# A change to a kernel

A Trainium2 kernel in Tile. Each change is traced through the code before it is run; then its result is given, and at the end why.

## The inputs

From the reference program:

~~~python
kernel_name = 'mk_seq_preln_d1_jaxref_r4_f6ece6'
~~~

The reference program's inputs, by name, type and shape:

~~~text
L0_attn_x: float32 [2, 2048, 256]
L0_attn_W1q: float32 [256, 256]
L0_attn_b1q: float32 [256]
L0_attn_W2q: float32 [256, 256]
L0_attn_b2q: float32 [256]
L0_attn_W1k: float32 [256, 256]
L0_attn_b1k: float32 [256]
L0_attn_W2k: float32 [256, 256]
L0_attn_b2k: float32 [256]
L0_attn_W1v: float32 [256, 256]
L0_attn_b1v: float32 [256]
L0_attn_W2v: float32 [256, 256]
L0_attn_b2v: float32 [256]
L0_attn_ln_w: float32 [256]
L0_attn_ln_b: float32 [256]
L0_ffn_tile_sigs: float32 [8, 32]
L0_ffn_W: float32 [8, 256, 256]
L0_ffn_b: float32 [8, 256]
~~~

## The kernel

This version passes the check below. Lines that stand in the diff are not repeated here, as marked.

~~~python
from contextlib import ExitStack
import numpy as np
import concourse.bass as bass
import concourse.tile as tile
from concourse import mybir
from concourse.bass import ds
from concourse._compat import with_exitstack
F32 = mybir.dt.float32
FR = mybir.dt.float32r
I32 = mybir.dt.int32
AF = mybir.ActivationFunctionType
ALU = mybir.AluOpType
AX = mybir.AxisListType
PSUM = bass.MemoryType.PSUM
DRAM = bass.MemoryType.DRAM
P = 128
B, T, D = 2, 2048, 256
NT = T // P
NE = 8
# ... lines 20 to 36 stand in the diff
    pool = ctx.enter_context(tc.tile_pool(name="pool", bufs=1))
    ps = ctx.enter_context(tc.tile_pool(name="ps", bufs=5, space=PSUM))
    pso = ctx.enter_context(tc.tile_pool(name="pso", bufs=2, space=PSUM))
    pss = ctx.enter_context(tc.tile_pool(name="pss", bufs=1, space=PSUM))
    dram = ctx.enter_context(tc.tile_pool(name="dram", bufs=1, space=DRAM))
    ncnt = [0]
    def t_(shape, dt, tag, bufs=1, pl=None):
        ncnt[0] += 1
        return (pl or pool).tile(shape, dt, tag=tag, name=f"{tag}_{ncnt[0]}", bufs=bufs)
    def mm_ps():
        return t_([P, 512], F32, "mm", 5, ps)
    def split(hi_eng, lo_eng, src, hi, lo):
        if hi_eng is nc.scalar:
            nc.scalar.copy(hi, src)
# ... lines 51 to 89 stand in the diff
    def stats(src, mv):
# ... lines 91 to 321 stand in the diff
        nc.vector.tensor_scalar(s2, sg, 0.0, None, op0=ALU.is_lt)
        nc.vector.tensor_tensor(s1, s1, s2, op=ALU.subtract)
        pm = mm_ps()
        for t in range(NT):
            nc.tensor.matmul(pm[:, t * NE : (t + 1) * NE], pe_t[t // GT][:, (t % GT) * P : (t % GT + 1) * P], s1, start=True, stop=True)
        W_ = NT * NE
        sc = t_([P, NT, NE], F32, "sc")
        nc.vector.tensor_copy(sc, pm[:, :W_].rearrange("p (t e) -> p t e", e=NE))
        mx = t_([P, NT], F32, "mx")
        nc.vector.tensor_reduce(mx, sc, axis=AX.X, op=ALU.max)
        eq = t_([P, NT, NE], F32, "eq")
        nc.vector.tensor_tensor(eq, sc, mx.unsqueeze(2).to_broadcast([P, NT, NE]), op=ALU.is_ge)
        ie = cs[:, C_IE : C_IE + NE]
        nc.vector.tensor_tensor(eq, eq, ie.unsqueeze(1).to_broadcast([P, NT, NE]), op=ALU.mult)
        mi = t_([P, NT], F32, "mi")
        nc.vector.tensor_reduce(mi, eq, axis=AX.X, op=ALU.min)
        oh = t_([P, NT, NE], F32, "oh")
        nc.vector.tensor_tensor(
            oh, mi.unsqueeze(2).to_broadcast([P, NT, NE]), ie.unsqueeze(1).to_broadcast([P, NT, NE]), op=ALU.is_equal
        )
        ix = t_([P, NT], F32, "ix")
# ... lines 343 to 366 stand in the diff
            pb = t_([P, n, NE], F32, "r_pb")
            rks = t_([P, n, NE], F32, "r_rks")
            ohs = t_([P, n, NE], F32, "r_ohs")
            i = 0
            while i < n:
                j = i
                while j + 1 < n and sgm[j + 1][1] == sgm[j][1] + 1:
                    j += 1
                a, w = sgm[i][1], j + 1 - i
                nc.vector.tensor_copy(pa[:, i : i + w, :], rk[:, 1, a : a + w, :])
                nc.vector.tensor_tensor(
                    rks[:, i : i + w, :], rk[:, 0, a : a + w, :], rk[:, 1, a : a + w, :], op=ALU.subtract
                )
                nc.vector.tensor_copy(ohs[:, i : i + w, :], oh[:, a : a + w, :])
                i = j + 1
            st = 1
            while st < n:
                nc.vector.tensor_copy(pb[:, :st, :], pa[:, :st, :])
                nc.vector.tensor_tensor(pb[:, st:, :], pa[:, st:, :], pa[:, : n - st, :], op=ALU.add)
                pa, pb = pb, pa
                st *= 2
            cnt = pa[:, n - 1, :]
            gt = t_([P, NE, n], F32, "r_gt")
            nc.vector.tensor_tensor(
                gt,
                cnt.unsqueeze(2).to_broadcast([P, NE, n]),
                cs[:, C_MT : C_MT + n].unsqueeze(1).to_broadcast([P, NE, n]),
                op=ALU.is_gt,
            )
            nbk = t_([P, NE], F32, "r_nbk")
            nc.vector.tensor_reduce(nbk, gt, axis=AX.X, op=ALU.add)
            ea = t_([P, NE], F32, "r_ea")
            eb = t_([P, NE], F32, "r_eb")
            nc.vector.tensor_copy(ea, nbk)
            for st in (1, 2, 4):
                nc.vector.tensor_copy(eb[:, :st], ea[:, :st])
                nc.vector.tensor_tensor(eb[:, st:], ea[:, st:], ea[:, : NE - st], op=ALU.add)
                ea, eb = eb, ea
            nc.vector.tensor_tensor(eb, ea, nbk, op=ALU.subtract)
            nc.vector.tensor_tensor(rks, rks, pa, op=ALU.add)
            nc.vector.scalar_tensor_tensor(
                rks, eb.unsqueeze(1).to_broadcast([P, n, NE]), float(P), rks, op0=ALU.mult, op1=ALU.add
            )
            nc.vector.tensor_tensor(rks, rks, ohs, op=ALU.mult)
            sf = t_([P, n], F32, "r_sf")
# ... lines 412 to 418 stand in the diff
                ea[0:1, :].unsqueeze(1).to_broadcast([1, nb, NE]),
                cs[0:1, C_BI : C_BI + nb].unsqueeze(2).to_broadcast([1, nb, NE]),
                op=ALU.is_le,
            )
            be = t_([1, nb], F32, "r_be")
            nc.vector.tensor_reduce(be, le, axis=AX.X, op=ALU.add)
# ... lines 425 to 476 stand in the diff
                oob_is_err=False,
# ... lines 478 to 519 stand in the diff
    "0x1.47ae140000000p-7", "0x1.7089340000000p-8", "0x1.9e7c660000000p-9", "0x1.d22a500000000p-10",
    "0x1.0624dc0000000p-10", "0x1.26d4280000000p-11", "0x1.4b96c00000000p-12", "0x1.74eea60000000p-13",
]
def _consts():
    c = np.zeros((P, C_W), np.float32)
    c[:, C_ID : C_ID + P] = np.eye(P)
    i = np.arange(P)
    c[:, C_MASK : C_MASK + P] = i[:, None] <= i[None, :]
    c[:, C_TRI : C_TRI + P] = i[:, None] < i[None, :]
# ... lines 529 to 534 stand in the diff
    ang = np.arange(T, dtype=np.float32)[:, None] * div
    pe = np.zeros((T, NPOS), np.float32)
    pe[:, 0::2] = np.sin(ang)
    pe[:, 1::2] = np.cos(ang)
    return c, rowid, np.ascontiguousarray(pe.T)
def kernel(**inputs):
    import concourse.bacc as _bacc
    from concourse.bass_utils import run_bass_kernel_spmd as _run
    a = {k: np.asarray(v) for k, v in inputs.items()}
    L = lambda n: a["L0_attn_" + n]
    cst, rowid, peT = _consts()
    arrays = {
        "x": L("x").reshape(B * T, D),
        "wmlp": np.stack([L("W1q"), L("W1k"), L("W1v"), L("W2q"), L("W2k"), L("W2v")]),
        "bcol": np.stack([L(n).reshape(2, P) for n in ("b1q", "b1k", "b1v", "b2q", "b2k")]).reshape(10, P).T,
        "brow": np.stack([L("b2v"), L("ln_w"), L("ln_b")]),
        "sigT": a["L0_ffn_tile_sigs"].T,
        "peT": peT,
        "wffn": a["L0_ffn_W"].transpose(0, 2, 1),
        "bffn": a["L0_ffn_b"],
        "cst": cst,
        "rowid": rowid,
    }
    arrays = {k: np.ascontiguousarray(v) for k, v in arrays.items()}
    nc = _bacc.Bacc("TRN2", target_bir_lowering=False, num_devices=1)
    args = [
        nc.dram_tensor(k, v.shape, mybir.dt.from_np(v.dtype), kind="ExternalInput").ap() for k, v in arrays.items()
    ]
    args.append(nc.dram_tensor("out", (B * T, D), F32, kind="ExternalOutput").ap())
    with tile.TileContext(nc) as tc:
        tile_kernel(tc, *args)
    r = _run(nc, [arrays], core_ids=[0])
    return r.results[0]["out"].reshape(B, T, D)
~~~

## The check

Each version is built for the chip and then run in the instruction-level simulator with its race detector on. The run must end, and the outputs must be finite and agree with the reference within bounds. A version can fail by a data race, a semaphore race, a deadlock, NaN or inf, wrong values, a read of memory that it has not written, or a refusal by the build. The simulator fills memory that was never written with NaN and refuses most reads of bytes that still belong to an earlier tile. Tile gives a tile its slot at its first write; tiles of one tag take their slots in the order in which the code first writes them, while other ready work may be reordered; a deadlock over slots is found when the kernel is built.

## Change 1, to the kernel above

~~~diff
--- before.py
+++ after.py
@@ -20,17 +20,20 @@
 NPOS = 32
 GT = 4
 GW = GT * P
+NG = B * T // GW
+GB = NG // B
+FAHEAD, FSTART = 3, 6
 EPS = 1e-5
 SCALE = 1.0 / float(np.sqrt(np.float32(256 * 512)))
 RW = 516
 OOB = 1 << 20
 SEGMENTS = [
-    [(0, t) for t in range(NT)],
-    [(1, t) for t in range(NT)],
+    [(0, t) for t in range(NT)] + [(1, t) for t in range(NT // 2)],
+    [(1, t) for t in range(NT // 2, NT)],
 ]
 NBLK = [len(s) + NE - 1 for s in SEGMENTS]
-C_ID, C_MASK, C_TRI, C_ONE, C_IE, C_MT, C_BI = 0, 128, 256, 384, 512, 520, 552
-C_W = C_BI + 40
+C_ID, C_MASK, C_TRI, C_ONE, C_IE, C_MT, C_BI, C_PI = 0, 128, 256, 384, 512, 520, 552, 592
+C_W = C_PI + NE - 1
 @with_exitstack
 def tile_kernel(ctx: ExitStack, tc: tile.TileContext, x, wmlp, bcol, brow, sigT, peT, wffn, bffn, cst, rowid, out):
     nc = tc.nc
@@ -51,39 +54,38 @@
         else:
             hi_eng.tensor_copy(hi, src)
         lo_eng.tensor_tensor(lo, src, hi, op=ALU.subtract)
-    x_tiles = {}
-    xflat = x
-    def load_x(g, per_chunk=False):
-        xt = t_([P, GT, D], F32, "x", 2)
-        src = xflat[g * GW : (g + 1) * GW, :].rearrange("(c p) d -> p c d", p=P)
-        if per_chunk:
-            for c in range(GT):
-                nc.sync.dma_start(xt[:, c, :], src[:, c, :])
-        else:
-            nc.sync.dma_start(xt, src)
-        x_tiles[g] = xt
-    load_x(0, True)
+    half = t_([P, 1], F32, "half")
+    nc.gpsimd.memset(half, -0.5)
+    warm = t_([P, 1], F32, "warm")
+    nc.scalar.activation(warm, half, AF.Gelu)
     cs = t_([P, C_W], F32, "cs")
-    nc.scalar.dma_start(cs, cst)
     ident = cs[:, C_ID : C_ID + P]
     maskT = cs[:, C_MASK : C_MASK + P]
     bc = t_([P, 10], F32, "bc")
-    nc.scalar.dma_start(bc, bcol)
-    half = t_([P, 1], F32, "half")
-    nc.gpsimd.memset(half, -0.5)
-    wh, wl = {}, {}
-    def load_w(m, eng_dma):
-        st = t_([P, 2, D], F32, "y", 3)
-        eng_dma.dma_start(st, wmlp[m].rearrange("(k p) n -> p k n", p=P))
-        h = t_([P, 2, D], FR, f"wh{m}")
-        l = t_([P, 2, D], FR, f"wl{m}")
-        split(nc.scalar, nc.vector, st, h, l)
-        wh[m], wl[m] = h, l
     rows_bc = t_([P, 3, D], F32, "rbc")
     bvc, lnw, lnb = rows_bc[:, 0, :], rows_bc[:, 1, :], rows_bc[:, 2, :]
+    now = [0]
+    due = {}
+    def later(n, f, *a):
+        due.setdefault(now[0] + n, []).append((f, a))
+    def slot(f, *a):
+        for g_, b_ in due.pop(now[0], []):
+            g_(*b_)
+        f(*a)
+        now[0] += 1
+    def idle():
+        pass
+    wst, wh, wl = {}, {}, {}
+    def load_w(m, eng):
+        wst[m] = t_([P, 2, D], F32, "y", 3)
+        eng.dma_start(wst[m], wmlp[m].rearrange("(k p) n -> p k n", p=P))
+    def split_w(m):
+        wh[m] = t_([P, 2, D], FR, f"wh{m}")
+        wl[m] = t_([P, 2, D], FR, f"wl{m}")
+        split(nc.scalar, nc.vector, wst[m], wh[m], wl[m])
     def rstd_of(mv, n):
-        r = t_([P, n], F32, f"rstd{n}", 3)
-        v = t_([P, n], F32, f"veps{n}", 3)
+        r = t_([P, n], F32, f"rstd{n}", 4)
+        v = t_([P, n], F32, f"veps{n}", 4)
         nc.vector.tensor_scalar_add(v, mv[:, :, 1], EPS)
         nc.gpsimd.tensor_tensor(r, v, half.to_broadcast([P, n]), op=ALU.pow)
         return r
@@ -91,231 +93,241 @@
         st = t_([P, 6], F32, "bst", 3)
         nc.vector.bn_stats(st, src)
         nc.vector.bn_aggr(mv, st)
-    xTs, xbs = {}, {}
-    def ln1(g, fine=False):
-        xt = x_tiles[g]
-        pT = [mm_ps() for _ in range(2)]
-        mv = t_([P, GT, 2], F32, "mv1", 2)
-        if fine:
-            rs = []
-            for c in range(GT):
-                stats(xt[:, c, :], mv[:, c, :])
-                rs.append(rstd_of(mv[:, c : c + 1, :], 1)[:, 0:1])
-        else:
-            for c in range(GT):
-                stats(xt[:, c, :], mv[:, c, :])
-            r4 = rstd_of(mv, GT)
-            rs = [r4[:, c : c + 1] for c in range(GT)]
-        for c in range(GT):
-            xn = t_([P, D], F32, "xn", 2)
-            nc.vector.tensor_scalar(xn, xt[:, c, :], mv[:, c, 0:1], rs[c], op0=ALU.subtract, op1=ALU.mult)
-            for k in range(2):
-                nc.tensor.transpose(pT[k][:, c * P : (c + 1) * P], xn[:, k * P : (k + 1) * P], ident)
-        xh, xl = [], []
-        for k in range(2):
-            h = t_([P, GW], FR, "xh", 3)
-            l = t_([P, GW], FR, "xl", 3)
-            split(nc.scalar, nc.vector, pT[k], h, l)
-            xh.append(h)
-            xl.append(l)
-        xTs[g] = (xh, xl)
-    def xb_of(g):
-        xt = x_tiles.pop(g)
-        xb = []
-        for c in range(GT):
-            b_ = t_([P, D], F32, "xb", 6)
-            nc.gpsimd.tensor_tensor(b_, xt[:, c, :], lnb, op=ALU.add)
-            xb.append(b_)
-        xbs[g] = xb
-    def mm6(po, lh, ll, rh, rl, first=True, last=True):
+    def mm6(po, lh, ll, rh, rl):
         seq = [(lh[0], rh[0]), (lh[1], rh[1]), (ll[0], rh[0]), (ll[1], rh[1]), (lh[0], rl[0]), (lh[1], rl[1])]
         for i, (a, b_) in enumerate(seq):
-            nc.tensor.matmul(po, a, b_, start=first and i == 0, stop=last and i == 5)
-    def layer1(g, m):
-        xh, xl = xTs[g]
-        hh, hl = [], []
-        for o in range(2):
-            pm = mm_ps()
-            osl = slice(o * P, (o + 1) * P)
-            mm6(pm, [wh[m][:, k, osl] for k in range(2)], [wl[m][:, k, osl] for k in range(2)], xh, xl)
-            h32 = t_([P, GW], F32, "f32", 4)
-            nc.scalar.activation(h32, pm, AF.Gelu, bias=bc[:, 2 * m + o : 2 * m + o + 1])
-            h = t_([P, GW], FR, "hh", 4)
-            l = t_([P, GW], FR, "hl", 4)
-            split(nc.vector, nc.gpsimd, h32, h, l)
-            hh.append(h)
-            hl.append(l)
-        return hh, hl
-    def layer2T(m, hh, hl, tag):
-        res = []
-        for o in range(2):
-            pm = mm_ps()
-            osl = slice(o * P, (o + 1) * P)
-            mm6(pm, [wh[m][:, k, osl] for k in range(2)], [wl[m][:, k, osl] for k in range(2)], hh, hl)
-            r = t_([P, GW], F32, tag, 2)
-            nc.scalar.activation(r, pm, AF.Identity, bias=bc[:, 2 * m + o : 2 * m + o + 1])
-            res.append(r)
-        return res
-    state = {}
-    def mlp(g):
-        hh, hl = layer1(g, 1)
-        k32 = layer2T(4, hh, hl, "k32")
-        hh, hl = layer1(g, 0)
-        q32 = layer2T(3, hh, hl, "q32")
-        qh, ql = [], []
+            nc.tensor.matmul(po, a, b_, start=i == 0, stop=i == 5)
+    G = [dict() for _ in range(NG)]
+    def load_x(g, per_chunk=False):
+        xt = t_([P, GT, D], F32, "x", 2)
+        src = x[g * GW : (g + 1) * GW, :].rearrange("(c p) d -> p c d", p=P)
+        if per_chunk:
+            for c in range(GT):
+                nc.sync.dma_start(xt[:, c, :], src[:, c, :])
+        else:
+            nc.sync.dma_start(xt, src)
+        G[g]["x"] = xt
+        G[g]["mv"] = t_([P, GT, 2], F32, "mv1", 2)
+        G[g]["r"] = [None] * GT
+        G[g]["xn"] = [None] * GT
+        G[g]["xb"] = [None] * GT
+    def ln1_stats(g, c, own=False):
+        d = G[g]
+        stats(d["x"][:, c, :], d["mv"][:, c, :])
+        if own:
+            d["r"][c] = rstd_of(d["mv"][:, c : c + 1, :], 1)[:, 0:1]
+    def ln1_rstd(g):
+        r4 = rstd_of(G[g]["mv"], GT)
+        G[g]["r"] = [r4[:, c : c + 1] for c in range(GT)]
+    def ln1_norm(g, c):
+        d = G[g]
+        d["xn"][c] = t_([P, D], F32, "xn", 4)
+        nc.vector.tensor_scalar(
+            d["xn"][c], d["x"][:, c, :], d["mv"][:, c, 0:1], d["r"][c], op0=ALU.subtract, op1=ALU.mult
+        )
+    def xb_of(g, c):
+        d = G[g]
+        d["xb"][c] = t_([P, D], F32, "xb", 6)
+        nc.gpsimd.tensor_tensor(d["xb"][c], d["x"][:, c, :], lnb, op=ALU.add)
+    def u_X(g, chunks=range(GT)):
+        d = G[g]
+        if "pT" not in d:
+            d["pT"] = [mm_ps() for _ in range(2)]
+        for c in chunks:
+            for k in range(2):
+                nc.tensor.transpose(d["pT"][k][:, c * P : (c + 1) * P], d["xn"][c][:, k * P : (k + 1) * P], ident)
+        if chunks[-1] == GT - 1:
+            d["xh"], d["xl"] = [], []
+            for k in range(2):
+                h = t_([P, GW], FR, "xh", 2)
+                l = t_([P, GW], FR, "xl", 2)
+                nc.scalar.copy(h, d["pT"][k])
+                d["xh"].append(h)
+                d["xl"].append(l)
+            later(1, X_lo, g)
+    def X_lo(g):
+        d = G[g]
         for k in range(2):
-            h = t_([P, GW], FR, "qh", 3)
-            l = t_([P, GW], FR, "ql", 3)
-            split(nc.vector, nc.vector, q32[k], h, l)
-            qh.append(h)
-            ql.append(l)
-        kth, ktl = [], []
-        for cp in range(2):
-            pm = mm_ps()
-            for j in range(2):
-                c = cp * 2 + j
-                for k in range(2):
-                    nc.tensor.transpose(pm[:, j * D + k * P : j * D + (k + 1) * P], k32[k][:, c * P : (c + 1) * P], ident)
-            h = t_([P, 2, D], FR, "kth", 3)
-            l = t_([P, 2, D], FR, "ktl", 3)
-            split(nc.scalar, nc.vector, pm.rearrange("p (j d) -> p j d", j=2), h, l)
-            for j in range(2):
-                kth.append(h[:, j, :])
-                ktl.append(l[:, j, :])
+            nc.vector.tensor_tensor(d["xl"][k], d["pT"][k], d["xh"][k], op=ALU.subtract)
+    def u_L1(g, m, o):
+        d = G[g]
+        pm = mm_ps()
+        osl = slice(o * P, (o + 1) * P)
+        mm6(pm, [wh[m][:, k, osl] for k in range(2)], [wl[m][:, k, osl] for k in range(2)], d["xh"], d["xl"])
+        h = t_([P, GW], FR, "hh", 4)
+        l = t_([P, GW], FR, "hl", 4)
+        h32 = t_([P, GW], F32, "f32", 4)
+        b1 = bc[:, 2 * m + o : 2 * m + o + 1]
+        nc.scalar.activation(h, pm, AF.Gelu, bias=b1)
+        nc.scalar.activation(h32, pm, AF.Gelu, bias=b1)
+        d.setdefault(("hh", m), []).append(h)
+        d.setdefault(("hl", m), []).append(l)
+        later(1, lambda: nc.vector.tensor_tensor(l, h32, h, op=ALU.subtract))
+    def u_L2(g, m, o):
+        d = G[g]
+        pm = mm_ps()
+        osl = slice(o * P, (o + 1) * P)
+        mm6(
+            pm,
+            [wh[m][:, k, osl] for k in range(2)],
+            [wl[m][:, k, osl] for k in range(2)],
+            d[("hh", m - 3)],
+            d[("hl", m - 3)],
+        )
+        r = t_([P, GW], F32, "q32" if m == 3 else "k32", 4 if m == 3 else 2)
+        nc.scalar.activation(r, pm, AF.Identity, bias=bc[:, 2 * m + o : 2 * m + o + 1])
+        d.setdefault("q" if m == 3 else "k", []).append(r)
+    def u_KT(g, cp):
+        d = G[g]
+        pm = mm_ps()
+        for j in range(2):
+            c = cp * 2 + j
+            for k in range(2):
+                nc.tensor.transpose(pm[:, j * D + k * P : j * D + (k + 1) * P], d["k"][k][:, c * P : (c + 1) * P], ident)
+        t32 = t_([P, 2, D], F32, "kt", 4)
+        nc.scalar.copy(t32, pm.rearrange("p (j d) -> p j d", j=2))
+        d.setdefault("kt", []).extend([t32[:, 0, :], t32[:, 1, :]])
+    def u_SC(g):
+        d = G[g]
         pm = mm_ps()
         for c in range(GT):
             csl = slice(c * P, (c + 1) * P)
             for k in range(2):
-                nc.tensor.matmul(pm[:, csl], k32[k][:, csl], q32[k][:, csl], start=k == 0, stop=k == 1)
-        s32 = t_([P, GT, P], F32, "f32", 4)
-        nc.vector.tensor_tensor(
-            s32, pm.rearrange("p (c i) -> p c i", c=GT), maskT.unsqueeze(1).to_broadcast([P, GT, P]), op=ALU.mult
-        )
-        sh = t_([P, GT, P], FR, "sh", 2)
-        sl = t_([P, GT, P], FR, "sl", 2)
-        split(nc.scalar, nc.gpsimd, s32, sh, sl)
-        hh, hl = layer1(g, 2)
-        vh, vl = [], []
-        for cp in range(2):
-            pm = mm_ps()
-            for j in range(2):
-                c = cp * 2 + j
-                csl = slice(c * P, (c + 1) * P)
-                mm6(
-                    pm[:, j * D : (j + 1) * D],
-                    [hh[k][:, csl] for k in range(2)],
-                    [hl[k][:, csl] for k in range(2)],
-                    [wh[5][:, k, :] for k in range(2)],
-                    [wl[5][:, k, :] for k in range(2)],
-                )
-            v32 = t_([P, 2, D], F32, "f32", 4)
-            nc.vector.scalar_tensor_tensor(
-                v32,
+                nc.tensor.matmul(pm[:, csl], d["k"][k][:, csl], d["q"][k][:, csl], start=k == 0, stop=k == 1)
+        s32 = t_([P, GT, P], F32, "s32", 2)
+        d["s"] = s32
+        later(
+            1,
+            lambda: nc.vector.tensor_tensor(
+                s32, pm.rearrange("p (c i) -> p c i", c=GT), maskT.unsqueeze(1).to_broadcast([P, GT, P]), op=ALU.mult
+            ),
+        )
+    def u_V(g, cp):
+        d = G[g]
+        pm = mm_ps()
+        for j in range(2):
+            csl = slice((cp * 2 + j) * P, (cp * 2 + j + 1) * P)
+            mm6(
+                pm[:, j * D : (j + 1) * D],
+                [d[("hh", 2)][k][:, csl] for k in range(2)],
+                [d[("hl", 2)][k][:, csl] for k in range(2)],
+                [wh[5][:, k, :] for k in range(2)],
+                [wl[5][:, k, :] for k in range(2)],
+            )
+        t32 = t_([P, 2, D], F32, "v32", 4)
+        d.setdefault("v", []).extend([t32[:, 0, :], t32[:, 1, :]])
+        later(
+            1,
+            lambda: nc.vector.scalar_tensor_tensor(
+                t32,
                 pm.rearrange("p (j d) -> p j d", j=2),
                 SCALE,
                 bvc.unsqueeze(1).to_broadcast([P, 2, D]),
                 op0=ALU.mult,
                 op1=ALU.add,
-            )
-            h = t_([P, 2, D], FR, "vh", 3)
-            l = t_([P, 2, D], FR, "vl", 3)
-            split(nc.scalar, nc.gpsimd, v32, h, l)
-            for j in range(2):
-                vh.append(h[:, j, :])
-                vl.append(l[:, j, :])
-        return dict(qh=qh, ql=ql, kth=kth, ktl=ktl, sh=sh, sl=sl, vh=vh, vl=vl)
-    def attn_chunk(g, c, m):
-        t = (g % 4) * GT + c
+            ),
+        )
+    state = {}
+    def u_PV(g, c):
+        d = G[g]
+        t = (g % GB) * GT + c
+        po = t_([P, D], F32, "po", 2, pso)
         csl = slice(c * P, (c + 1) * P)
-        po = t_([P, D], F32, "po", 2, pso)
-        nc.tensor.matmul(po, m["sh"][:, c, :], m["vh"][c], start=True, stop=False)
-        nc.tensor.matmul(po, m["sl"][:, c, :], m["vh"][c], start=False, stop=False)
-        nc.tensor.matmul(po, m["sh"][:, c, :], m["vl"][c], start=False, stop=t == 0)
+        nc.tensor.matmul(po, d["s"][:, c, :], d["v"][c], start=True, stop=t == 0)
         if t > 0:
-            Sh, Sl = state["hl"]
-            mm6(
-                po,
-                [m["qh"][k][:, csl] for k in range(2)],
-                [m["ql"][k][:, csl] for k in range(2)],
-                [Sh[:, k, :] for k in range(2)],
-                [Sl[:, k, :] for k in range(2)],
-                first=False,
-            )
-        if t < NT - 1:
-            if t == 0:
-                state["ps"] = t_([P, 2, D], F32, "st", 1, pss)
-            S = state["ps"]
             for k in range(2):
-                ksl = slice(k * P, (k + 1) * P)
-                prods = [(m["kth"][c], m["vh"][c]), (m["ktl"][c], m["vh"][c]), (m["kth"][c], m["vl"][c])]
-                for i, (a, b_) in enumerate(prods):
-                    nc.tensor.matmul(
-                        S[:, k, :],
-                        a[:, ksl],
-                        b_,
-                        start=t == 0 and k == 0 and i == 0,
-                        stop=i == 2,
-                        skip_group_check=True,
-                    )
-            Sh = t_([P, 2, D], FR, "Sh", 1)
-            Sl = t_([P, 2, D], FR, "Sl", 1)
-            split(nc.scalar, nc.vector, S, Sh, Sl)
-            state["hl"] = (Sh, Sl)
-        return po
-    def post_chunk(g, c, po):
-        b_, t = g // 4, (g % 4) * GT + c
+                nc.tensor.matmul(po, d["q"][k][:, csl], state["S"][:, k, :], start=False, stop=k == 1)
+        p = dict(po=po, t=t, b=g // GB, g=g, c=c)
+        post_0(p)
+        later(1, post_1, p)
+        later(2, post_2, p)
+        later(3, post_3, p)
+    def u_ST(g, c):
+        d = G[g]
+        t = (g % GB) * GT + c
+        if t == NT - 1:
+            return
+        if t == 0:
+            state["ps"] = t_([P, 2, D], F32, "st", 1, pss)
+        for k in range(2):
+            nc.tensor.matmul(
+                state["ps"][:, k, :],
+                d["kt"][c][:, k * P : (k + 1) * P],
+                d["v"][c],
+                start=t == 0 and k == 0,
+                stop=True,
+                skip_group_check=True,
+            )
+        state["S"] = t_([P, 2, D], F32, "S", 2)
+        nc.scalar.copy(state["S"], state["ps"])
+    def post_0(p):
+        t = p["t"]
+        br = p["br"] = t_([P, D], F32, "br", 3)
+        if p["b"] == 0:
+            nc.gpsimd.indirect_dma_start(
+                out=br,
+                out_offset=None,
+                in_=bffn,
+                in_offset=bass.IndirectOffsetOnAxis(ap=R["ix"][:, t : t + 1], axis=0),
+                bounds_check=NE - 1,
+                oob_is_err=False,
+            )
+            nc.sync.dma_start(bstage[t * P : (t + 1) * P, :], br)
+        else:
+            nc.sync.dma_start(br, bstage[t * P : (t + 1) * P, :])
+    def post_1(p):
         mv = t_([P, 1, 2], F32, "mvo", 3)
-        stats(po, mv[:, 0, :])
-        r = rstd_of(mv, 1)
-        u = t_([P, D], F32, "u", 2)
-        nc.vector.scalar_tensor_tensor(u, po, mv[:, 0, 0:1], lnw, op0=ALU.subtract, op1=ALU.mult)
-        x1 = t_([P, D], F32, "x1", 2)
-        nc.vector.scalar_tensor_tensor(x1, u, r[:, 0:1], xbs[g][c], op0=ALU.mult, op1=ALU.add)
-        mv2 = t_([P, 1, 2], F32, "mvp", 3)
-        stats(x1, mv2[:, 0, :])
-        r2 = rstd_of(mv2, 1)
-        rw = t_([P, RW], F32, "rw", 3)
-        nc.vector.tensor_scalar(rw[:, D : 2 * D], x1, mv2[:, 0, 0:1], r2[:, 0:1], op0=ALU.subtract, op1=ALU.mult)
-        br = t_([P, D], F32, "br", 2)
-        nc.sync.dma_start(br, bstage[t * P : (t + 1) * P, :])
-        nc.gpsimd.tensor_tensor(rw[:, 0:D], x1, br, op=ALU.add)
-        gt = b_ * NT + t
-        nc.vector.tensor_copy(rw[:, 512:516].bitcast(I32), rid[:, gt : gt + 1].to_broadcast([P, 4]))
-        seg, pos = where[(b_, t)]
+        stats(p["po"], mv[:, 0, :])
+        p["r"] = rstd_of(mv, 1)
+        p["u"] = t_([P, D], F32, "u", 2)
+        nc.vector.scalar_tensor_tensor(p["u"], p["po"], mv[:, 0, 0:1], lnw, op0=ALU.subtract, op1=ALU.mult)
+    def post_2(p):
+        x1 = p["x1"] = t_([P, D], F32, "x1", 2)
+        nc.vector.scalar_tensor_tensor(x1, p["u"], p["r"][:, 0:1], G[p["g"]]["xb"][p["c"]], op0=ALU.mult, op1=ALU.add)
+        mv = p["mv"] = t_([P, 1, 2], F32, "mvp", 3)
+        stats(x1, mv[:, 0, :])
+        p["r2"] = rstd_of(mv, 1)
+        rw = p["rw"] = t_([P, RW], F32, "rw", 3)
+        gt = p["b"] * NT + p["t"]
+        nc.vector.tensor_copy(rw[:, 2 * D : RW].bitcast(I32), R["rid"][:, gt : gt + 1].to_broadcast([P, RW - 2 * D]))
+        nc.gpsimd.tensor_tensor(rw[:, 0:D], x1, p["br"], op=ALU.add)
+    def post_3(p):
+        rw = p["rw"]
+        nc.vector.tensor_scalar(
+            rw[:, D : 2 * D], p["x1"], p["mv"][:, 0, 0:1], p["r2"][:, 0:1], op0=ALU.subtract, op1=ALU.mult
+        )
+        seg, pos = where[(p["b"], p["t"])]
+        scatter_row(seg, rw, R["slot"][seg][:, pos : pos + 1])
+    def scatter_row(seg, row, sl):
         ii = nc.gpsimd.indirect_dma_start(
             out=srt[seg],
-            out_offset=bass.IndirectOffsetOnAxis(ap=slots[seg][:, pos : pos + 1], axis=0),
-            in_=rw,
+            out_offset=bass.IndirectOffsetOnAxis(ap=sl, axis=0),
+            in_=row,
             in_offset=None,
             bounds_check=NBLK[seg] * P - 1,
             oob_is_err=False,
         )
-        tc.declare_no_dep(ii.ins, group=f"srt{seg}", reason="every token has a row of its own")
+        tc.declare_no_dep(ii.ins, group=f"srt{seg}", reason="every row is written once")
         tc.add_to_no_dep_group(f"srt{seg}", ii.ins)
     where = {}
     for s, sg in enumerate(SEGMENTS):
         for i, bt in enumerate(sg):
             where[bt] = (s, i)
-    rid = t_([P, B * NT], I32, "rid")
+    R = dict(rid=t_([P, B * NT], I32, "rid"), slot=[], pad=[], be=[])
     srt = [dram.tile([NBLK[s] * P, RW], F32, tag=f"srt{s}", name=f"srt{s}") for s in range(len(SEGMENTS))]
     bstage = dram.tile([T, D], F32, tag="bstage", name="bstage")
-    slots, bes = [], []
-    def routing():
-        nc.sync.dma_start(rid, rowid)
-        zt = t_([P, RW], F32, "rw", 3)
-        nc.vector.memset(zt[:, :512], 0.0)
-        nc.vector.memset(zt[:, 512:516].bitcast(I32), OOB)
-        for s in range(len(SEGMENTS)):
-            nc.sync.dma_start(
-                srt[s].rearrange("(n p) c -> p n c", p=P),
-                zt.unsqueeze(1).to_broadcast([P, NBLK[s], RW]),
-            )
-        pe_t = []
+    zt = t_([P, RW], F32, "zt")
+    sg = t_([NPOS, NE], F32, "sg")
+    pe_t = []
+    def route_loads():
+        nc.sync.dma_start(R["rid"], rowid)
+        nc.sync.dma_start(sg, sigT)
         for i in range(T // GW):
-            pe_t.append(t_([NPOS, GW], F32, "f32", 4))
+            pe_t.append(t_([NPOS, GW], F32, "q32", 4))
             nc.sync.dma_start(pe_t[i], peT[:, i * GW : (i + 1) * GW])
-        sg = t_([NPOS, NE], F32, "sg")
-        nc.sync.dma_start(sg, sigT)
+        nc.gpsimd.memset(zt[:, : 2 * D], 0.0)
+        nc.gpsimd.memset(zt[:, 2 * D : RW].bitcast(I32), OOB)
+    def u_route():
         s1 = t_([NPOS, NE], F32, "s1")
         s2 = t_([NPOS, NE], F32, "s2")
         nc.vector.tensor_scalar(s1, sg, 0.0, None, op0=ALU.is_gt)
@@ -343,24 +355,20 @@
         nc.vector.tensor_scalar_add(ix, mi, float(NE))
         ixi = t_([P, NT], I32, "ixi")
         nc.vector.tensor_copy(ixi, ix)
-        for t in range(NT):
-            bt = t_([P, D], F32, "br", 2)
-            nc.gpsimd.indirect_dma_start(
-                out=bt,
-                out_offset=None,
-                in_=bffn,
-                in_offset=bass.IndirectOffsetOnAxis(ap=ixi[:, t : t + 1], axis=0),
-                bounds_check=NE - 1,
-                oob_is_err=False,
-            )
-            nc.sync.dma_start(bstage[t * P : (t + 1) * P, :], bt)
+        R["ix"], R["oh"] = ixi, oh
+    def u_rank():
+        oh = R["oh"]
+        W_ = NT * NE
         pm = mm_ps()
         ohf = oh.rearrange("p t e -> p (t e)")
         nc.tensor.matmul(pm[:, 0:W_], cs[:, C_TRI : C_TRI + P], ohf, start=True, stop=True)
         nc.tensor.matmul(pm[:, W_ : 2 * W_], cs[:, C_ONE : C_ONE + P], ohf, start=True, stop=True)
         rk = t_([P, 2, NT, NE], F32, "rk")
         nc.vector.tensor_copy(rk, pm[:, : 2 * W_].rearrange("p (a t e) -> p a t e", a=2, e=NE))
-        for s, sgm in enumerate(SEGMENTS):
+        R["rk"] = rk
+    def route_seg(s):
+        sgm, oh, rk = SEGMENTS[s], R["oh"], R["rk"]
+        if True:
             n = len(sgm)
             nb = NBLK[s]
             pa = t_([P, n, NE], F32, "r_pa")
@@ -412,7 +420,34 @@
             nc.vector.tensor_reduce(sf, rks, axis=AX.X, op=ALU.add)
             si = t_([P, n], I32, f"si{s}")
             nc.vector.tensor_copy(si, sf)
-            slots.append(si)
+            R["slot"].append(si)
+            npad = NE - 1
+            cn = t_([P, NE], F32, "r_cn")
+            nc.vector.tensor_copy(cn, cnt)
+            pd = t_([P, NE], F32, "r_pd")
+            nc.vector.scalar_tensor_tensor(pd, nbk, float(P), cn, op0=ALU.mult, op1=ALU.subtract)
+            pin = pd
+            for st in (1, 2, 4):
+                pn = t_([P, NE], F32, f"r_pn{st}")
+                nc.vector.tensor_copy(pn[:, :st], pin[:, :st])
+                nc.vector.tensor_tensor(pn[:, st:], pin[:, st:], pin[:, : NE - st], op=ALU.add)
+                pin = pn
+            nc.vector.tensor_tensor(pd, pin, pd, op=ALU.subtract)
+            pq = t_([P, npad, NE], F32, "r_pq")
+            pi = cs[:, C_PI : C_PI + npad]
+            nc.vector.tensor_tensor(
+                pq,
+                pd.unsqueeze(1).to_broadcast([P, npad, NE]),
+                pi.unsqueeze(2).to_broadcast([P, npad, NE]),
+                op=ALU.is_le,
+            )
+            nc.vector.tensor_tensor(pq, pq, cn.unsqueeze(1).to_broadcast([P, npad, NE]), op=ALU.mult)
+            pf = t_([P, npad], F32, "r_pf")
+            nc.vector.tensor_reduce(pf, pq, axis=AX.X, op=ALU.add)
+            nc.vector.tensor_tensor(pf, pf, pi, op=ALU.add)
+            pint = t_([P, npad], I32, f"pint{s}")
+            nc.vector.tensor_copy(pint, pf)
+            R["pad"].append(pint)
             le = t_([1, nb, NE], F32, "r_le")
             nc.vector.tensor_tensor(
                 le,
@@ -425,52 +460,67 @@
             nc.vector.tensor_scalar(be, be, float(NE - 1), float(D), op0=ALU.min, op1=ALU.mult)
             bi = t_([1, nb], I32, f"bi{s}")
             nc.vector.tensor_copy(bi, be)
-            bes.append(bi)
-    fh = [t_([P, NE, D], FR, f"fh{k}") for k in range(2)]
-    fl = [t_([P, NE, D], FR, f"fl{k}") for k in range(2)]
-    def load_ffn():
-        for e in range(NE):
-            st = t_([P, 2, D], F32, "y", 3)
-            nc.sync.dma_start(st, wffn[e].rearrange("(k p) n -> p k n", p=P))
-            for k in range(2):
-                split(nc.scalar, nc.gpsimd, st[:, k, :], fh[k][:, e, :], fl[k][:, e, :])
-    def ffn_pair(s, b0):
-        n = min(2, NBLK[s] - b0)
-        bt = t_([P, 2, RW], F32, "fb", 2)
-        nc.sync.dma_start(bt[:, :n, :], srt[s][b0 * P : (b0 + n) * P, :].rearrange("(j p) c -> p j c", p=P))
+            R["be"].append(bi)
+    fh = t_([P, 2, NE, D], FR, "fh")
+    fl = t_([P, 2, NE, D], FR, "fl")
+    fst = {}
+    def ffn_load(e):
+        fst[e] = t_([P, 2, D], F32, "y", 3)
+        nc.sync.dma_start(fst[e], wffn[e].rearrange("(k p) n -> p k n", p=P))
+    def ffn_split(e):
+        split(nc.scalar, nc.vector, fst[e], fh[:, :, e, :], fl[:, :, e, :])
+    def F_load(f):
+        s, b0 = f["s"], f["b0"]
+        n = f["n"] = min(2, NBLK[s] - b0)
+        f["bt"] = t_([P, 2, RW], F32, "fb", 4)
+        nc.sync.dma_start(f["bt"][:, :n, :], srt[s][b0 * P : (b0 + n) * P, :].rearrange("(j p) c -> p j c", p=P))
+    def u_FT(f):
+        n, bt = f["n"], f["bt"]
         pT = mm_ps()
         for j in range(n):
             for k in range(2):
                 nc.tensor.transpose(
                     pT[:, (j * 2 + k) * P : (j * 2 + k + 1) * P], bt[:, j, D + k * P : D + (k + 1) * P], ident
                 )
-        xh = t_([P, 512], FR, "fxh", 1)
-        xl = t_([P, 512], FR, "fxl", 1)
-        split(nc.scalar, nc.vector, pT[:, : n * D], xh[:, : n * D], xl[:, : n * D])
+        f["xh"] = t_([P, 512], FR, "fxh", 2)
+        f["xl"] = t_([P, 512], FR, "fxl", 2)
+        nc.scalar.copy(f["xh"][:, : n * D], pT[:, : n * D])
+        later(
+            1,
+            lambda: nc.vector.tensor_tensor(
+                f["xl"][:, : n * D], pT[:, : n * D], f["xh"][:, : n * D], op=ALU.subtract
+            ),
+        )
+    def u_FM(f):
+        n, bt, s, b0 = f["n"], f["bt"], f["s"], f["b0"]
         pm = mm_ps()
         for j in range(n):
             e = nc.values_load(
-                bes[s][0:1, b0 + j : b0 + j + 1],
+                R["be"][s][0:1, b0 + j : b0 + j + 1],
                 engines=(mybir.EngineType.PE,),
                 min_val=0,
                 max_val=(NE - 1) * D,
                 skip_runtime_bounds_check_because="limited to the last expert where it is computed",
             )
-            lh = [xh[:, (j * 2 + k) * P : (j * 2 + k + 1) * P] for k in range(2)]
-            ll = [xl[:, (j * 2 + k) * P : (j * 2 + k + 1) * P] for k in range(2)]
             mm6(
                 pm[:, j * D : (j + 1) * D],
-                lh,
-                ll,
-                [fh[k].rearrange("p e o -> p (e o)")[:, ds(e, D)] for k in range(2)],
-                [fl[k].rearrange("p e o -> p (e o)")[:, ds(e, D)] for k in range(2)],
-            )
+                [f["xh"][:, (j * 2 + k) * P : (j * 2 + k + 1) * P] for k in range(2)],
+                [f["xl"][:, (j * 2 + k) * P : (j * 2 + k + 1) * P] for k in range(2)],
+                [fh[:, k, :, :].rearrange("p e o -> p (e o)")[:, ds(e, D)] for k in range(2)],
+                [fl[:, k, :, :].rearrange("p e o -> p (e o)")[:, ds(e, D)] for k in range(2)],
+            )
+        f["pm"] = pm
+        later(1, F_out, f)
+    def F_out(f):
+        n, bt = f["n"], f["bt"]
         y = t_([P, 2, D], F32, "y", 3)
-        nc.vector.tensor_tensor(y[:, :n, :], pm[:, : n * D].rearrange("p (j d) -> p j d", d=D), bt[:, :n, 0:D], op=ALU.add)
+        nc.vector.tensor_tensor(
+            y[:, :n, :], f["pm"][:, : n * D].rearrange("p (j d) -> p j d", d=D), bt[:, :n, 0:D], op=ALU.add
+        )
         for j in range(n):
             ii = nc.gpsimd.indirect_dma_start(
                 out=out,
-                out_offset=bass.IndirectOffsetOnAxis(ap=bt[:, j, 512:513].bitcast(I32), axis=0),
+                out_offset=bass.IndirectOffsetOnAxis(ap=bt[:, j, 2 * D : 2 * D + 1].bitcast(I32), axis=0),
                 in_=y[:, j, :],
                 in_offset=None,
                 bounds_check=B * T - 1,
@@ -478,42 +528,140 @@
             )
             tc.declare_no_dep(ii.ins, group="out", reason="every token has a row of its own")
             tc.add_to_no_dep_group("out", ii.ins)
-    load_w(1, nc.scalar)
-    load_w(4, nc.scalar)
-    load_w(0, nc.scalar)
-    load_w(3, nc.scalar)
-    load_w(2, nc.scalar)
-    load_w(5, nc.scalar)
-    nc.sync.dma_start(rows_bc, brow.unsqueeze(0).to_broadcast([P, 3, D]))
-    nc.vector.tensor_scalar_mul(bvc, bvc, SCALE)
-    ln1(0, True)
-    xb_of(0)
-    load_x(1)
-    pend = []
-    m = mlp(0)
-    routing()
-    for g in range(8):
-        if g + 1 < 8:
-            ln1(g + 1)
-        if g == 1:
-            load_ffn()
+    seg_end = {s: (sg_[-1][0] * NT + sg_[-1][1]) // GT for s, sg_ in enumerate(SEGMENTS)}
+    blocks = {s: [dict(s=s, b0=b0) for b0 in range(0, NBLK[s], 2)] for s in seg_end}
+    loaded = [0]
+    def expert_units(fs):
+        u = []
+        for i, f in enumerate(fs):
+            nxt = fs[i + FAHEAD] if i + FAHEAD < len(fs) else None
+            u.append((u_FT, f, nxt))
+            if i > 0:
+                u.append((u_FM, fs[i - 1]))
+        u.append((u_FM, fs[-1]))
+        return u
+    def spread(a, b):
+        r, j = [], 0
+        for i, x_ in enumerate(a):
+            r.append(x_)
+            while j < len(b) and (j + 1) * (len(a) + 1) <= (i + 1) * (len(b) + 1):
+                r.append(b[j])
+                j += 1
+        return r + b[j:]
+    with tc.manual_schedule():
+        load_x(0, True)
+        nc.scalar.dma_start(cs[:, 0:P], cst[:, 0:P])
+        nc.scalar.dma_start(bc, bcol)
+        load_w(1, nc.scalar)
+        load_w(0, nc.sync)
+        load_w(4, nc.scalar)
+        nc.scalar.activation(warm, half, AF.Gelu)
+        nc.sync.dma_start(rows_bc, brow.unsqueeze(0).to_broadcast([P, 3, D]))
+        nc.sync.dma_start(cs[:, P:], cst[:, P:])
         for c in range(GT):
-            po = attn_chunk(g, c, m)
-            post_chunk(g, c, po)
-            if g >= 4 and pend:
-                if len(pend) > 4:
-                    ffn_pair(*pend.pop(0))
-        if g == 3:
-            pend = [(0, b0) for b0 in range(0, NBLK[0], 2)]
-        if g + 1 < 8:
-            xb_of(g + 1)
-            if g + 2 < 8:
-                load_x(g + 2)
-            m = mlp(g + 1)
-    for p_ in pend:
-        ffn_pair(*p_)
-    for b0 in range(0, NBLK[1], 2):
-        ffn_pair(1, b0)
+            ln1_stats(0, c, True)
+            if c > 0:
+                ln1_norm(0, c - 1)
+        ln1_norm(0, GT - 1)
+        split_w(1)
+        route_loads()
+        fpend = []
+        for it in range(-1, NG):
+            n, g = it + 1, it
+            M = []
+            if n < NG:
+                M = [(u_L1, n, 1, 0), (u_L1, n, 1, 1), (u_L1, n, 0, 0), (u_L1, n, 0, 1), (u_L2, n, 4, 0)]
+                M += [(u_L2, n, 4, 1), (u_L1, n, 2, 0), (u_L1, n, 2, 1), (u_L2, n, 3, 0), (u_L2, n, 3, 1)]
+                M += [(u_KT, n, 0), (u_KT, n, 1), (u_V, n, 0)]
+                if n + 1 < NG:
+                    M += [(u_X, n + 1)]
+                M += [(u_V, n, 1), (u_SC, n)]
+            A = []
+            if g >= 0:
+                for c in range(GT):
+                    A.append([(u_PV, g, c), (u_ST, g, c)])
+            side = {}
+            def beside(i, f, *a):
+                side.setdefault(i, []).append((f, a))
+            if it == -1:
+                M.insert(0, (u_X, 0))
+                M.insert(3, (u_route,))
+                M.insert(5, (u_rank,))
+                for i, m in ((1, 0), (3, 4), (6, 2), (8, 3), (10, 5)):
+                    beside(i, split_w, m)
+                    if m != 0 and m != 4:
+                        beside(i - 4, load_w, m, nc.sync)
+                beside(2, load_x, 1)
+                beside(9, lambda: nc.vector.tensor_scalar_mul(bvc, bvc, SCALE))
+                beside(14, route_seg, 0)
+                beside(16, route_seg, 1)
+            if n < NG:
+                o = 3 if it >= 0 else 8
+                for c in range(GT):
+                    beside(o + c, xb_of, n, c)
+                if n + 1 < NG:
+                    if it >= 0:
+                        beside(0, load_x, n + 1)
+                    o = 11 if it >= 0 else 7
+                    for c in range(GT):
+                        beside(o + c, ln1_stats, n + 1, c)
+                        beside(o + 5 + c // 2, ln1_norm, n + 1, c)
+                    beside(o + 3, ln1_rstd, n + 1)
+            if it in (0, 1):
+                for i in range(4):
+                    e = 4 * it + i
+                    beside(5 * i, ffn_load, e)
+                    beside(5 * i + 4, ffn_split, e)
+            if it in (2, 3):
+                for i in range(NE - 1):
+                    beside(2 * i, lambda s, j: scatter_row(s, zt, R["pad"][s][:, j : j + 1]), it - 2, i)
+            units = []
+            if M:
+                for i, u in enumerate(M):
+                    units.append(u)
+                    if A and i in (1, 4, 7, 11):
+                        units += A.pop(0)
+            units += [u for a in A for u in a]
+            for s, e_ in seg_end.items():
+                if it == e_ + 1:
+                    fpend = expert_units(blocks[s])
+                    for i in range(FAHEAD):
+                        beside(FSTART + i, F_load, blocks[s][i])
+            if fpend:
+                k = min(len(fpend), 12 if M else 10)
+                fu, fpend = fpend[:k], fpend[k:]
+                units = units[:8] + spread(units[8:], fu) if M else spread(units, fu)
+            for i, u in enumerate(units):
+                for f, a in side.pop(i, []):
+                    f(*a)
+                if u[0] is u_FT and u[2] is not None:
+                    F_load(u[2])
+                slot(u[0], *(u[1:2] if u[0] is u_FT else u[1:]))
+            for i in sorted(side):
+                for f, a in side[i]:
+                    f(*a)
+        for s, e_ in seg_end.items():
+            if e_ + 1 >= NG:
+                k = 8
+                for u in fpend[:0]:
+                    pass
+                head_, fpend = fpend, []
+                for i, u in enumerate(head_):
+                    if i == len(head_) - FAHEAD or (i == 0 and len(head_) < FAHEAD):
+                        pass
+                    if u[0] is u_FT and u[2] is not None:
+                        F_load(u[2])
+                    slot(u[0], *(u[1:2] if u[0] is u_FT else u[1:]))
+                while len(due):
+                    slot(idle)
+                for i in range(FAHEAD):
+                    F_load(blocks[s][i])
+                for u in expert_units(blocks[s]):
+                    if u[0] is u_FT and u[2] is not None:
+                        F_load(u[2])
+                    slot(u[0], *(u[1:2] if u[0] is u_FT else u[1:]))
+        while due:
+            slot(idle)
 _DIV = [
     "0x1.0000000000000p+0", "0x1.1feb340000000p-1", "0x1.43d1360000000p-2", "0x1.6c310e0000000p-3",
     "0x1.9999980000000p-4", "0x1.ccab820000000p-5", "0x1.030dc40000000p-5", "0x1.235a740000000p-6",
@@ -529,6 +677,7 @@
     c[:, C_ONE : C_ONE + P] = 1.0
     c[:, C_IE : C_IE + NE] = np.arange(NE) - NE
     c[:, C_MT : C_MT + 32] = np.arange(32) * P
+    c[:, C_PI : C_PI + NE - 1] = np.arange(NE - 1)[None, :] * P + i[:, None]
     c[:, C_BI : C_BI + 40] = np.arange(40)
     rowid = (np.arange(B * NT)[None, :] * P + i[:, None]).astype(np.int32)
     div = np.array([float.fromhex(h) for h in _DIV], np.float32)
~~~

### Trace

1. Hunks in order.
- Constants: NG = 4096/512 = 8, GB = 4, FAHEAD = 3, FSTART = 6. SEGMENTS become 24 and 8 tiles, NBLK 31 and 15, and `cs` gains C_PI.
- Set-up: x loading moves later, the queue of deferred work (`later`, `slot`) is added, weights load and split separately (tag "y", 3), and rstd/veps get 4 slots.
- Main part: the work becomes units u_X, u_L1, u_L2, u_KT, u_SC, u_V, u_PV, u_ST and post_0..3. New tags are kt 4, s32 2, v32 4, S 2, zt; q32 is 4 and shared with pe_t. xb stays at 6 slots.
- Routing: it is split into route_loads, u_route, u_rank and route_seg, with the bias gather moved to post_0; pad rows are scattered instead of a bulk fill of `srt`.
- FFN: F_load (fb 4), u_FT (fxh/fxl 2), u_FM, F_out.
- Driver: `with tc.manual_schedule():` runs units in slots, with side work at unit indices.
- `_consts` fills C_PI.

2. Constants. C_MT has 32 entries and n is at most 24; C_BI has 40 and nb is at most 31. C_PI ends at 592 + 7 = C_W. For segment 0 the run-merging loop stops where tile 15 is followed by tile 0, so `rk` slices stay within 16. These closed.

3. Do the pads cover all of `srt`? Segment 0 has 24·128 tokens plus 7·128 pads = 31·128 rows. Pad j goes to j plus the counts of experts whose exclusive pad sum is at most j, which lies after those tokens. Pads are scattered at it = 2 and 3. seg_end is 23//4 = 5 and 31//4 = 7, so segment 0 is read from it = 6. Every row has a writer before its read.

4. PSUM: 5 + 2 + 1 = 8 banks. Each "mm" tile is read in its own slot or at the start of the next. In u_ST `start=t == 0 and k == 0` clears the bits of the whole bank, so k = 1 overwrites, then both add. The Trainium skill's PSUM page gives that clearing rule and allows a synchronised read in mid-group. u_PV opens its own bank. No Pool operand is in PSUM: `rw`, `br`, `x1`, `xb` are SBUF. Holds.

5. First trip, it = -1. After the inserts M is X0(0), L1 1(1,2), route(3), L1 0,0(4), rank(5), L1 0,1(6), L2 4(7,8), L1 2(9,10), L2 3(11,12), KT(13,14), V0(15), X1(16), V1(17), SC(18). Tag "y": loads 1, 0, 4, then 2 at side 2, 3 at side 4, 5 at side 6. The splits freeing them are before unit 0, at side 1 and at side 3. Each split precedes the first use: 0 before unit 4, 4 before 7, 2 before 9, 3 before 11, 5 before 15. pe_t holds the four q32 slots until route at unit 3, and q32 is next written at unit 11. Closed.

6. hh/hl with 4 slots: L1 m=2 o=0 is the fifth tile and needs L1 m=1 o=0, last read by L2 m=4 o=1, which stands just ahead of it. xh/xl with 2: X(n+1) follows all six L1 units of n. SC's mask is deferred to slot 0 of the next trip, ahead of PV at slot 2. All in order.

7. Trip it = 0, unit indices. Chunks of A follow M1, M4, M7, M11: M0=0, M1=1, PV0=2, ST0=3, M2=4, M3=5, M4=6, PV1=7, ST1=8, M5=9, and so on. PV defers post_1 by one slot and post_2 by two. So post_2 of PV(0,0) runs at the start of slot 4, and post_1 and post_2 of PV(0,1) at the start of slots 8 and 9.

8. Does xb with 6 slots suffice? `beside(o + c, xb_of, n, c)` with o = 3 writes xb(1,0) before slot 3, xb(1,1) before 4, xb(1,2) before 5, xb(1,3) before 6. Group 0's four tiles were written at it = -1 and are last read in post_2 by `G[p["g"]]["xb"][p["c"]]`.
- Before slot 3: four live, xb(1,0) is the fifth.
- Before slot 4: xb(1,1) is the sixth.
- Slot 4 begins with post_2 of chunk 0, which frees xb(0,0); xb(1,2) before slot 5 takes it.
- Before slot 6: xb(0,1), xb(0,2), xb(0,3), xb(1,0), xb(1,1), xb(1,2) are all live. xb(1,3) has no slot until post_2 of chunk 1, at slot 9.

9. Could that be only a delay? The write is `nc.gpsimd.tensor_tensor(d["xb"][c], ...)` on Pool. The read that frees a slot is the VectorE op making `x1`, with scalar `p["r"][:, 0:1]`. That r comes from post_1 through `rstd_of`, whose last line is `nc.gpsimd.tensor_tensor(r, v, half..., op=ALU.pow)`, on Pool, placed at slot 8. In written order Pool meets xb_of(1,3) first. The write waits for x1 of chunk 1, x1 waits for that pow, and the pow stands behind the write on the same queue, which is FIFO by the skill's PSUM page. xb(0,2) and xb(0,3) are released later still and xb(1,·) only in the next trip. The ring is closed. Under manual_schedule the written order is taken as the order of each engine. Moving the pow ahead of the write would open it, but the pow depends on PV1, written after it.

10. The fb tag, similarly. The first three loads are ahead; before FT0 comes load 3, and before FT1 load 4, the fifth tile. Its slot belongs to block 0, last read by F_out, which follows FM0, written after FT1. On a strict total order this also has no slot. With only per-engine order SP merely waits, since F_out needs nothing that SP issues after load 4 unless a PV's `br` load falls in between. This is a second, weaker suspicion, met at it = 6, later.

11. Remaining places. br 3, rw 3, u 2, x1 2: the post stages are one slot apart and PV units at least two, so tiles turn over. S 2: written in ST(t), read in PV(t+1). x 2: load_x(n+1) follows the xb_of of n-1 in the previous trip. xn 4: norms at 16 and 17, X at 21, the previous X long past. Space sums to roughly 201 KiB per partition, below about 208.

12. Weighing. Values, pads, PSUM flags and weight order show no fault. The xb slot ring arises in the second trip for any data: six live tiles, and a seventh on Pool ahead of the Pool op that must run before any is released. It is met before the fb case, and the build finds it. The forecast is a deadlock over slots at build; the main doubt is how freely manual_schedule reorders.

Verdict before the run: it deadlocks (chance of passing: 13 in 100).

### Result

The version deadlocked.

~~~text
DeadlockException: Deadlock detected!
Tile xb_213_702 (needed by I-703, InstTensorTensor from kernel.py::131) is waiting for a slot of tag 'xb' of pool 'pool' (bufs=6); all of that tag's slots are held by xb_100_340, xb_108_362, xb_188_635, xb_196_652, xb_207_681, xb_92_319.
If the tiles on a line above must be live at the same time, raise bufs= for their tag or give some of them another tag.
  line 713, in kernel: with tile.TileContext(nc) as tc:
~~~

## Trying a fix

Steps 8 and 9 found this: `xb_213_702` is xb(1,3); 92, 100, 108 are xb(0,1..3), and 188, 196, 207 are xb(1,0..2). Overlapping groups need 4 + 4 = 8 slots. Step 10's fb order has the same slip; `FAHEAD` 1 fits its four slots.

~~~diff
--- before.py
+++ after.py
@@ -23,5 +23,5 @@
 NG = B * T // GW
 GB = NG // B
-FAHEAD, FSTART = 3, 6
+FAHEAD, FSTART = 1, 6
 EPS = 1e-5
 SCALE = 1.0 / float(np.sqrt(np.float32(256 * 512)))
@@ -128,5 +128,5 @@
     def xb_of(g, c):
         d = G[g]
-        d["xb"][c] = t_([P, D], F32, "xb", 6)
+        d["xb"][c] = t_([P, D], F32, "xb", 8)
         nc.gpsimd.tensor_tensor(d["xb"][c], d["x"][:, c, :], lnb, op=ALU.add)
     def u_X(g, chunks=range(GT)):
~~~

Before group n+1's xb writes, group n-1's tiles are released, so eight slots hold every overlap. Load i+1 then stands before FT i with only blocks i-2, i-1 and i unreleased, so four fb slots suffice. The xb increase adds 2 KiB to about 202, under 208. The main risks are left-out allocations, a further ring in the per-engine order, or a value or race fault hidden until the build ends; passing is somewhat likelier than not. Chance of passing: 66 in 100.

The patched version passed the check.

The run confirms that the two edits together pass the check; the patched version was not run on a chip. "Overlapping groups need 4 + 4 = 8 slots" is false: xb(0,0) is released before the fourth write, so seven hold the overlap in written order. Step 11's roughly 201 KiB plus 2 KiB is still under 208. The patch cures the `xb` fault. `FAHEAD` 1 loads one block ahead instead of three; no run showed that this hunk was needed.

## Why change 1 failed

Under `manual_schedule`, on an engine that it orders, a write that needs a slot deadlocks when every op that would release one depends on an instruction standing behind that write on the same engine. The slot rule comes from the check and the message, the order from the code under `manual_schedule`. Before the change `xb_of(g + 1)` was written after all of group g's `post_chunk` calls, so six slots sufficed.

On a chip. The build stops while the instructions are being ordered, so no program exists and nothing reaches a chip.

The trace in hindsight. The forecast was right. Steps 7 to 9 decided it: slots 4 and 9, six live tiles, then the Pool ring.

Step 6 has two false details. In trip `it` = 6 `spread` puts an expert unit after SC, so that mask opens that unit's slot, not slot 0 of the next trip. The other is "ahead of PV at slot 2". In the last trip `M` is empty, so the first PV is unit 0. The mask still comes first, because it is popped in the expert unit's slot at the end of trip 6.

Step 9's "written order is taken as the order of each engine" under `manual_schedule` was a guess about the builder; the result agrees with it.

Step 10's second suspicion stays unsettled, since the failing build stopped on `xb` and the patched version no longer has that order.

To carry over. When a hand-ordered schedule moves the writes of a rotating tag ahead of the deferred reads that free it, count the live tiles at each write. Then check whether the releasing chain needs a later instruction on the writer's own engine.
